# A change to a kernel

A Trainium2 kernel in raw Bass. Each change is traced through the code before it is run; then its result is given, and at the end why.

## The inputs

From the reference program:

~~~python
kernel_name = 'mk_rec_standalone_d1_rec_r8_f56a24'
_drawn_inputs = setup_inputs
def setup_inputs(seed: int=0):
    np.random.seed(seed)
    _w = jnp.asarray
    def _rec_inputs():
        import jax
        import jax.numpy as jnp
        _rk = jax.random.key(seed)
        r_users = jax.random.randint(jax.random.fold_in(_rk, 1), (1024,), 19, 49991, jnp.int32)
        return r_users
    r_users = _rec_inputs()
    def _L0_rec_setup():
        import jax, jax.numpy as jnp
        import numpy as np
        NUM_USERS = 6250
        NUM_ITEMS = 12500
        N_NODES = NUM_USERS + NUM_ITEMS
        NNZ = 250000
        LATENT = 64
        MINI = 16
        N_LAYERS = 3
        BATCH = 1024
        def _propagate(all_emb, rows, cols, vals):
            acc = all_emb
            x = all_emb
            for _ in range(N_LAYERS):
                x = jax.ops.segment_sum(vals[:, None] * x[cols], rows, num_segments=N_NODES)
                acc = acc + x
            return acc / (N_LAYERS + 1)
        def _upsample_nearest(x):
            idx = jnp.arange(LATENT) * MINI // LATENT
            return x[:, idx]
        key = jax.random.key(seed)
        ks = jax.random.split(key, 10)
        return {'emb_user': 0.1 * jax.random.normal(ks[0], (NUM_USERS, LATENT), jnp.float32), 'emb_item': 0.1 * jax.random.normal(ks[1], (NUM_ITEMS, LATENT), jnp.float32), 'bias_user': jnp.zeros((NUM_USERS, 1), jnp.float32), 'bias_item': jnp.zeros((NUM_ITEMS, 1), jnp.float32), 'mm_emb_user': 0.1 * jax.random.normal(ks[2], (NUM_USERS, MINI), jnp.float32), 'mm_emb_item': 0.1 * jax.random.normal(ks[3], (NUM_ITEMS, MINI), jnp.float32), 'graph_vals': jax.random.uniform(ks[4], (NNZ,), jnp.float32) / 32.0, 'users': jax.random.randint(ks[5], (BATCH,), 0, NUM_USERS, jnp.int32), 'graph_rows': jax.random.randint(ks[6], (NNZ,), 0, N_NODES, jnp.int32), 'graph_cols': jax.random.randint(ks[7], (NNZ,), 0, N_NODES, jnp.int32)}
    _L0_rec_all = _L0_rec_setup()
    _L0_rec_in = {k: v for k, v in _L0_rec_all.items() if k in ('emb_user', 'emb_item', 'bias_user', 'bias_item', 'mm_emb_user', 'mm_emb_item', 'graph_vals', 'graph_rows', 'graph_cols')}
    del _L0_rec_all
    return {'r_users': r_users, 'L0_rec_emb_user': _L0_rec_in['emb_user'], 'L0_rec_emb_item': _L0_rec_in['emb_item'], 'L0_rec_bias_user': _L0_rec_in['bias_user'], 'L0_rec_bias_item': _L0_rec_in['bias_item'], 'L0_rec_mm_emb_user': _L0_rec_in['mm_emb_user'], 'L0_rec_mm_emb_item': _L0_rec_in['mm_emb_item'], 'L0_rec_graph_vals': _L0_rec_in['graph_vals'], 'L0_rec_graph_rows': _L0_rec_in['graph_rows'], 'L0_rec_graph_cols': _L0_rec_in['graph_cols']}
def setup_inputs(seed=0):
    import zlib
    import numpy as np
    out = dict(_drawn_inputs(seed))
    spreads = {'L0_rec_bias_user': (0.0, 0.44), 'L0_rec_bias_item': (0.0, 0.1)}
    factors = {'L0_rec_emb_user': 8.0,
     'L0_rec_emb_item': 8.0,
     'L0_rec_mm_emb_user': 8.0,
     'L0_rec_mm_emb_item': 8.0,
     'L0_rec_graph_vals': 8.0}
    for name, (base, spread) in spreads.items():
        noise = np.random.default_rng([zlib.crc32(name.encode()), seed]).standard_normal(out[name].shape)
        drawn = base * np.exp(spread * noise) if base else spread * noise
        out[name] = jnp.asarray(drawn.astype(out[name].dtype))
    for name, factor in factors.items():
        out[name] = (out[name] * factor).astype(out[name].dtype)
    return out
~~~

## The kernel

This version passes the check below. Parts that the changes do not touch are left out, as marked.

~~~python
import itertools
from contextlib import ExitStack
import concourse.bass as bass
from concourse import mybir
FP32 = mybir.dt.float32
BF16 = mybir.dt.bfloat16
I32 = mybir.dt.int32
ALU = mybir.AluOpType
ACT = mybir.ActivationFunctionType
AX = mybir.AxisListType
P = 128
USERS, ITEMS, F, MINI = 6250, 12500, 64, 16
NODES = USERS + ITEMS
NNZ = 250000
BATCH = 1024
LAYERS = 3
TILES = -(-NODES // P)
LOG_N = 18
WIDE = (1 << LOG_N) // P
LOG_WIDE = LOG_N - 7
T = 1960
LAST_E = NNZ - (P - 1) * T
FILL_ROW = 255 * P
SENTINEL = -float(1 << 100)
SUPERS = -(-TILES // 2)
BLOCK = 4
CHUNK = P * BLOCK
RUNS = TILES + 2
PAD = BLOCK - 1
PER_SUPER = PAD * (RUNS - 1) + CHUNK - 1
REAL = -(-(NNZ + SUPERS * PER_SUPER) // CHUNK)
DUMMIES = REAL * CHUNK - NNZ
EXTRA = DUMMIES - SUPERS * PER_SUPER
NEVER = 1.0e6
HALF = 64
ROWS_M = 3 * HALF
MWIDE = 16 * ROWS_M
CHUNKS_M = 4 * ROWS_M
SKIP = CHUNKS_M - REAL
CH0 = SKIP // 8 * 8
CHUNKS = CHUNKS_M - CH0
BODIES = CHUNKS // 8
P0 = CH0 // 4
B_FIRST = (2 * HALF * 1024 - DUMMIES) // WIDE
B_EDGE = 2 * HALF * 1024 - DUMMIES - B_FIRST * WIDE
B_LEN = (HALF - B_FIRST) * WIDE
assert CH0 % 4 == 0 and BODIES * 8 == CHUNKS and 0 < B_EDGE < WIDE
PIECE_P = [(P0, HALF, HALF + P0), (HALF, 2 * HALF, 0), (2 * HALF, ROWS_M, 2 * HALF)]
UB = 64
MOST_BLOCKS = (NNZ + SUPERS * (PAD * TILES + PAD)) // BLOCK
UNITS = -(-(MOST_BLOCKS + TILES * UB) // UB)
IU = 8
ITERS = -(-UNITS // IU)
ITERS += ITERS % 2
UNITS = ITERS * IU
UCOLS = -(-UNITS // P)
POSTS = UNITS * UB
ROW = BLOCK * F + BLOCK // 2
HROW = ROW // 2
assert POSTS % P == 0 and (POSTS // P) % 4 == 0
HG = 14
HIST = T // HG
assert HIST * HG == T and HIST % 2 == 0
VALUES = TILES + 1
PASSES = [(k, [j for j in range(k - 1, -1, -1) if j >= 9] if k > LOG_WIDE else [],
           [j for j in range(k - 1, -1, -1) if j < 9 or k <= LOG_WIDE]) for k in range(1, LOG_N + 1)]
WITHIN = {7: 0, 8: 1, 2: 2, 3: 3, 4: 4, 5: 5, 6: 6, 0: 7, 1: 8, 9: 9, 10: 10}
UTILES = -(-USERS // P)
U_LANES = USERS - (UTILES - 1) * P
I_FIRST = UTILES * P - USERS
I_TILES = (NODES // P) - UTILES
I_LAST = NODES - (NODES // P) * P
PIECES = [(UTILES, UTILES + 12), (UTILES + 12, TILES), (0, UTILES)]
TOT_DONE = len(PIECES)
SPLIT = 21
SPLITS = TILES // SPLIT
assert SPLITS * SPLIT == TILES
PARTS = 3
XT = PARTS * F
NB = 500
MT = BATCH // P
def build(nc, users, emb_u, emb_i, bias_u, bias_i, mm_u, mm_i, vals, rows, cols, out):
    lanes_d = nc.dram_tensor("lanes_d", [1, CHUNKS_M * CHUNK], BF16)
    dummies_d = nc.dram_tensor("dummies_d", [1, B_LEN], I32)
    delta_d = nc.dram_tensor("delta_d", [1, SUPERS * RUNS], FP32)
    posts = nc.dram_tensor("posts", [POSTS + CHUNKS * P, ROW], FP32)
    bias_parts = nc.dram_tensor("bias_parts", [3, ITEMS], BF16)
    unit_map = nc.dram_tensor("unit_map", [P, UCOLS], I32)
    user_rows = nc.dram_tensor("user_rows", [P * UTILES, F], FP32)
    out_v = out.rearrange("(p m) n -> p m n", m=MT)
    posts_flat = posts.rearrange("r w -> (r w)")
    with ExitStack() as ctx:
        def sb(name, shape, dt):
            return ctx.enter_context(nc.sbuf_tensor(name, shape, dt))
        def sem(name):
            return ctx.enter_context(nc.semaphore(name))
# ... lines 97 to 99 left out
        ring = sb("ring", [P, 10400], FP32)
# ... lines 101 to 104 left out
        keys = [store[:, b * MWIDE:(b + 1) * MWIDE] for b in range(2)]
        loads = [store[:, (2 + b) * MWIDE:(3 + b) * MWIDE] for b in range(2)]
# ... lines 107 to 109 left out
        cols_i = total[:, T:2 * T].bitcast(I32)
# ... lines 111 to 116 left out
        bits_b = ring[:, 4400:4400 + T].bitcast(I32)
# ... lines 118 to 123 left out
        def table(a, n, rows_=SUPERS):
            return total[0:rows_, a:a + n]
        W = RUNS + 1
        cum, nom, start, taken = (table(a * 160, W) for a in range(4))
        start_i = table(640, W).bitcast(I32)
        incl, blocks, delta = (table(800 + a * 160, RUNS) for a in range(3))
        each, run_f, key_f = (table(1300 + a * 960, PER_SUPER) for a in range(3))
        key_n = table(4200, PER_SUPER).bitcast(I32)
        units, upto, base = (table(5200 + a * 160, TILES, P) for a in range(3))
        units_i = table(5700, TILES, P).bitcast(I32)
        below = total[:, 6000:6000 + UCOLS * TILES // 2].bitcast(BF16).rearrange("p (j t) -> p j t", t=TILES)
        b_raw = ring[:, 0:1024]
        b_keys = ring[:, 1024:2048]
        bits_m = total[:, 0:MWIDE].bitcast(I32)
        lanes_b = total[:, MWIDE:MWIDE + MWIDE // 2].bitcast(BF16)
        bits_l = total[:, 2 * MWIDE:3 * MWIDE].bitcast(I32)
        vals_m = sb("vals_m", [P, CHUNKS, BLOCK], FP32)
        lanes_m = sb("lanes_m", [P, CHUNKS, BLOCK], BF16)
        dest_m = sb("dest_m", [P, CHUNKS], I32)
        super_x = sb("super_x", [1, CHUNKS], I32)
        unit_off = ring[0:1, 3000:3000 + P * UCOLS].bitcast(I32)
        slot_off = sb("slot_off", [1, P * UCOLS], I32)
        first_off = sb("first_off", [1, P * UCOLS // IU], I32)
        idx = [ring[:, h * 1024:(h + 1) * 1024].bitcast(BF16) for h in range(2)]
        xt = [ring[:, 2048 + s * XT:2048 + (s + 1) * XT].bitcast(BF16) for s in range(4)]
        hot = [ring[:, 2816 + s * CHUNK:2816 + (s + 1) * CHUNK].bitcast(BF16).rearrange("p (k e) -> p k e", k=2) for s in range(4)]
# ... lines 150 to 211 left out
        psum = ctx.enter_context(nc.psum_tensor("psum", [P, 8, 512], FP32))
# ... lines 213 to 216 left out
        masks = [psum[:, 2 * b:2 * b + 2, :].rearrange("p a c -> p (a c)").bitcast(I32) for b in range(2)]
# ... lines 218 to 232 left out
        s_above = sem("s_above")
        s_blocks = sem("s_blocks")
        s_perrow = sem("s_perrow")
        s_dkeys = sem("s_dkeys")
        s_dkout = sem("s_dkout")
        s_bload = sem("s_bload")
        s_bkeys = sem("s_bkeys")
        s_delta = sem("s_delta")
        s_deltad = sem("s_deltad")
        s_key = sem("s_key")
        s_flip = sem("s_flip")
        s_mask = sem("s_mask")
        s_load = sem("s_load")
        s_ahead = sem("s_ahead")
        s_lturn = sem("s_lturn")
        s_turned = sem("s_turned")
        s_novals = sem("s_novals")
        s_lanes = sem("s_lanes")
        s_lanesd = sem("s_lanesd")
        s_decoded = sem("s_decoded")
        s_uword = sem("s_uword")
        s_umap = sem("s_umap")
        s_uoff = sem("s_uoff")
        s_x1 = sem("s_x1")
        s_xr = sem("s_xr")
# ... lines 258 to 308 left out
        def piece_of(n):
            return max(k + 1 for k, (a, b) in enumerate(PIECES) for _, t, m in batches[n] if t < b and a < t + m)
        def width(n):
            return sum(k for _, _, k in batches[n]) * P
        def pair(of, bit, way):
            at = WITHIN[bit] if way == 1 or bit < LOG_WIDE else bit - LOG_WIDE
            v = of[:, 0:WIDE].rearrange("p (a w c) -> p a w c", w=2, c=1 << at)
            return [v[:, :, 0, :]], [v[:, :, 1, :]]
        def merged(of, bit, way):
            if way == 2 and bit == 10:
                cuts = ((0, WIDE, WIDE // 2), (WIDE, MWIDE, HALF))
            elif way == 2:
                cuts = ((0, MWIDE, 512 if bit == 9 else 1 << (bit - LOG_WIDE)),)
            else:
                cuts = ((0, MWIDE, 1 << WITHIN[bit]),)
            views = [of[:, a:b].rearrange("p (a w c) -> p a w c", w=2, c=c) for a, b, c in cuts]
            return [v[:, :, 0, :] for v in views], [v[:, :, 1, :] for v in views]
        def group(of, g):
            if g == 2:
                return [of[:, WIDE:MWIDE].rearrange("p (k o s) -> p o k s", o=2, s=HALF)]
            return [of[:, 0:WIDE].rearrange("p (o k s) -> p o k s", o=2, s=P)[:, :, :, g * HALF:(g + 1) * HALF]]
        def by_row(of, p):
            if p == 2 * HALF:
                return of[:, WIDE:MWIDE].rearrange("p (k o s) -> p s o k", o=2, s=HALF)
            s, n = (HALF + P0, HALF - P0) if p == P0 else (0, HALF)
            return of[:, 0:WIDE].rearrange("p (o k s) -> p s o k", o=2, s=P)[:, s:s + n, :, :]
        MSTEPS_HIGH = [16, 15, 14, 13, 12, 11, 10, 9]
        MSTEPS_LOW = [8, 7, 6, 5, 4, 3, 2, 1, 0]
        TURNS = 2 * (LOG_N - LOG_WIDE)
        SORT_STEPS = sum(len(a) + len(b) for _, a, b in PASSES)
        KEY_SORTED = SORT_STEPS + 4 * TURNS
        KEY_M1 = KEY_SORTED + 6
        KEY_HIGH = KEY_M1 + 2 + len(MSTEPS_HIGH)
        KEY_M2 = KEY_HIGH + 6
        KEY_LOW = KEY_M2 + len(MSTEPS_LOW)
        KEY_M3 = KEY_LOW + 6
        LOAD_HIGH = SORT_STEPS + 2 + len(MSTEPS_HIGH)
        LOAD_LOW = LOAD_HIGH + len(MSTEPS_LOW)
        LT_M1 = 4 * TURNS + 4
        LT_M2 = LT_M1 + 6
        LT_M3 = LT_M2 + 6
        TN_M1 = 8 * TURNS
        TN_M2 = TN_M1 + 10
        TN_M3 = TN_M2 + 12
        AT_SORTED = (SORT_STEPS + TURNS) % 2
        AT_M1 = 1 - AT_SORTED
        AT_HIGH = (AT_M1 + 1 + len(MSTEPS_HIGH)) % 2
        AT_M2 = 1 - AT_HIGH
        AT_LOW = (AT_M2 + len(MSTEPS_LOW)) % 2
        AT_M3 = 1 - AT_LOW
        AHEADS = SORT_STEPS + 1 + len(MSTEPS_HIGH) + len(MSTEPS_LOW)
        block = ctx.enter_context(nc.Block())
        @block.sync
        def _(sp):
# ... lines 363 to 365 left out
            sp.wait_ge(s_blank, 2)
            sp.dma_start(cols_i[0:P - 1, :], cols[0:(P - 1) * T].rearrange("(p t) -> p t", t=T)).then_inc(s_cols, 16)
            sp.dma_start(cols_i[P - 1:P, 0:LAST_E], cols[(P - 1) * T:NNZ].rearrange("(p t) -> p t", p=1)).then_inc(s_cols, 16)
            sp.wait_ge(s_blank, 4)
            for dst, ue, ie, s in ((new3, emb_u, emb_i, s_emb), (mini, mm_u, mm_i, s_mini)):
# ... lines 371 to 443 left out
        def _(act):
# ... lines 445 to 447 left out
            act.dma_start(bias_f[:, :], bias_i.rearrange("(p n) -> p n", p=125)).then_inc(s_bias, 16)
            act.dma_start(who[:, :], users.rearrange("(p m) -> p m", m=MT)).then_inc(s_who, 16)
            steps = turns = at = 0
            def ahead():
                if steps:
                    act.wait_ge(s_load, steps)
                else:
                    act.wait_ge(s_vals, 32)
                    act.wait_ge(s_blank, 4)
                if turns:
                    act.wait_ge(s_lturn, 4 * turns)
                nc.scalar.activation(loads[1 - at][:, 0:WIDE], loads[at][:, 0:WIDE], ACT.Copy).then_inc(s_ahead, 1)
            def bring():
                act.wait_ge(s_load, steps)
                for b in range(4):
                    act.wait_ge(s_turned, 8 * turns + 4 + b + 1)
                    nc.scalar.activation(loads[1 - at][:, b * 512:(b + 1) * 512], psum[:, 4 + b, :],
                                         ACT.Copy).then_inc(s_lturn, 1)
            for k, second_way, first_way in PASSES:
                if second_way:
                    bring()
                    turns, at = turns + 1, 1 - at
                    for j in second_way:
                        ahead()
                        steps, at = steps + 1, 1 - at
                    bring()
                    turns, at = turns + 1, 1 - at
                for j in first_way:
                    ahead()
                    steps, at = steps + 1, 1 - at
            act.wait_ge(s_load, SORT_STEPS)
            for b in range(4):
                act.wait_ge(s_turned, TN_M1 + 6 + b + 1)
                nc.scalar.activation(loads[AT_M1][:, b * 512:(b + 1) * 512], psum[:, 6 + b % 2, :], ACT.Copy).then_inc(s_lturn, 1)
            def ahead_m(n, at):
                act.wait_ge(s_load, n)
                nc.scalar.activation(loads[1 - at], loads[at], ACT.Copy).then_inc(s_ahead, 1)
            act.wait_ge(s_novals, 1)
            act.wait_ge(s_lturn, LT_M1)
            ahead_m(SORT_STEPS, AT_M1)
            for n in range(len(MSTEPS_HIGH)):
                ahead_m(SORT_STEPS + 2 + n, (AT_M1 + 1 + n) % 2)
            act.wait_ge(s_load, LOAD_HIGH)
            for b in range(6):
                act.wait_ge(s_turned, TN_M2 + 6 + b + 1)
                nc.scalar.activation(loads[AT_M2][:, b * 512:(b + 1) * 512], psum[:, 6 + b % 2, :], ACT.Copy).then_inc(s_lturn, 1)
            act.wait_ge(s_lturn, LT_M2)
            for n in range(len(MSTEPS_LOW)):
                ahead_m(LOAD_HIGH + n, (AT_M2 + n) % 2)
            act.wait_ge(s_load, LOAD_LOW)
            for b in range(6):
                act.wait_ge(s_turned, TN_M3 + 6 + b + 1)
                nc.scalar.activation(loads[AT_M3][:, b * 512:(b + 1) * 512], psum[:, 6 + b % 2, :], ACT.Copy).then_inc(s_lturn, 1)
            act.wait_ge(s_decoded, 1)
            act.wait_ge(s_x0, 1)
            act.wait_ge(s_zeroed, 64)
            def cast_one(layer, q):
                a, b = q * SPLIT, (q + 1) * SPLIT
                nc.scalar.activation(xparts[:, a:b, 0, :], new3[:, a:b, :], ACT.Copy).then_inc(s_x1, 1)
            def cast_two(layer, q):
                a, b = q * SPLIT, (q + 1) * SPLIT
                act.wait_ge(s_xr, layer * SPLITS + q + 1)
                nc.scalar.activation(xparts[:, a:b, 1, :], rest[q % 2], ACT.Copy).then_inc(s_x2, 1)
# ... lines 511 to 530 left out
            def stage(n):
                act.wait_ge(s_tot, TOT_DONE - len(PIECES) + piece_of(n))
                if n >= 2:
                    act.wait_ge(s_it, n - 1)
                for q, t, k in batches[n]:
                    last = nc.scalar.activation(
                        istage[:, n % 2, q:q + k, :, :],
                        total[:, t * F:(t + k) * F].rearrange("p (t o f) -> p t o f", t=k, o=1).broadcast_to([P, k, 2, F]),
                        ACT.Copy, scale=1.0 / (LAYERS + 1))
                last.then_inc(s_stage, 1)
            def second(n):
                act.wait_ge(s_rest1, n + 1)
                w = width(n)
                if n >= 2:
                    act.wait_ge(s_placed, n - 1)
                nc.scalar.activation(part2[:, n % 2, 0:w], rest1[:, n % 2, 0:w], ACT.Copy).then_inc(s_part2, 1)
# ... lines 547 to 563 left out
            def rate(j, first):
                for m in range(MT):
                    act.wait_ge(s_rate, j * MT + (m + 1))
                    if not first:
                        act.wait_ge(s_out[m], j * 16)
                    nc.scalar.activation(rated[:, m, :], psum[:, m, 0:NB], ACT.Sigmoid,
                                         bias=who_bias[:, m:m + 1]).then_inc(s_sig, 1)
# ... lines 571 to 573 left out
        @block.gpsimd
        def _(pool):
            pool.iota(iota_i[:, :], pattern=[[1, RUNS]], base=0, channel_multiplier=0).then_inc(s_const, 1)
            pool.iota(lane_i[:, :], pattern=[[1, 1]], base=0, channel_multiplier=1).then_inc(s_const, 1)
            pool.iota(unit_no[:, :], pattern=[[1, UCOLS]], base=0, channel_multiplier=UCOLS).then_inc(s_const, 1)
            pool.iota(nom_i[:, 0:RUNS], pattern=[[PAD, RUNS]], base=0, channel_multiplier=PER_SUPER).then_inc(s_const, 1)
            pool.iota(nom_i[:, RUNS:RUNS + 1], pattern=[[1, 1]], base=PER_SUPER, channel_multiplier=PER_SUPER).then_inc(s_const, 1)
            pool.iota(each_i, pattern=[[1, PER_SUPER]], base=0, channel_multiplier=PER_SUPER).then_inc(s_const, 1)
            pool.iota(run_i.rearrange("p (r e) -> p r e", e=PAD), pattern=[[1, RUNS - 1], [0, PAD]], base=256,
                      channel_multiplier=256).then_inc(s_const, 1)
            pool.memset(edge_f, SENTINEL).then_inc(s_const, 1)
            pool.memset(blank, 0.0).then_inc(s_const, 1)
            pool.wait_ge(s_bkeys, 1)
            pool.iota(order_i, pattern=[[P, CHUNKS]], base=(CH0 - SKIP) * P, channel_multiplier=0).then_inc(s_orders, 1)
            pool.wait_ge(s_zeroed, 64)
            for layer in range(LAYERS):
                done = layer * CHUNKS
                pool.wait_ge(s_taken, (layer + 1) * SPLITS)
                pool.wait_ge(s_x3, (layer + 1) * SPLITS)
                pool.memset(new[:, :], 0.0).then_inc(s_clean, 1)
                with pool.Fori(0, BODIES) as i:
                    for n in range(8):
                        h, c = n // 4, n % 4
                        pool.wait_ge(s_msg, i * 8 + (done + n + 9))
                        pool.sem_inc(s_pace, 1)
                        pool.indirect_dma_start(
                            out=posts[:, :], out_offset=bass.IndirectOffsetOnAxis(ap=dring[:, h, c:c + 1], axis=0),
                            in_=msg[:, n, :], in_offset=None).then_inc(s_scat[h], 16)
            pool.wait_ge(s_whoidx, 1)
            for m in range(MT):
                pool.indirect_dma_start(
                    out=who_bias[:, m:m + 1], out_offset=None, in_=bias_u[:, :],
                    in_offset=bass.IndirectOffsetOnAxis(ap=who_i[:, 0, m:m + 1], axis=0)).then_inc(s_whobias, 16)
            pool.wait_ge(s_urows, 16)
            for m in range(MT):
                pool.indirect_dma_start(
# ... lines 610 to 612 left out
        def _(dve):
            chain = [0]
            def link(ins):
                chain[0] += 1
                ins.then_inc(s_dve, 1)
                dve.wait_ge(s_dve, chain[0])
            nc.vector.memset(rows_i[96:P, LAST_E:T], FILL_ROW).then_inc(s_blank, 1)
            nc.vector.memset(cols_i[96:P, LAST_E:T], 0).then_inc(s_blank, 1)
            nc.vector.memset(loads[0][:, T:WIDE], 0.0)
            nc.vector.memset(loads[0][96:P, LAST_E:T], 0.0).then_inc(s_blank, 1)
            nc.vector.memset(new3[:, TILES - 1, :], 0.0)
            nc.vector.memset(mini[:, TILES - 1, :], 0.0).then_inc(s_blank, 1)
# ... lines 625 to 660 left out
            def hot_group(i, s, first):
                if not first:
                    dve.wait_ge(s_hotused, i * 2 + (s - 1))
                of = [b[:, bass.ds(i * (2 * HG) + s * HG, HG)].rearrange("p (o c) -> p o c", o=1) for b in (col_b, row_b)]
                split = SUPERS * HG
                nc.vector.tensor_tensor(hots[s][:, 0:split].rearrange("p (v c) -> p v c", c=HG), of[0].broadcast_to([P, SUPERS, HG]),
                                        value_no[:, 0:SUPERS, :], ALU.is_equal)
                nc.vector.tensor_tensor(hots[s][:, split:split + VALUES * HG].rearrange("p (v c) -> p v c", c=HG), of[1].broadcast_to([P, VALUES, HG]),
                                        value_no[:, :, :], ALU.is_equal).then_inc(s_hot, 1)
            for s in range(2):
                hot_group(0, s, True)
            with dve.Fori(1, HIST // 2) as i:
                for s in range(2):
                    hot_group(i, s, False)
            dve.wait_ge(s_hot, HIST)
            key_i = keys[0].bitcast(I32)
            real = key_i[:, 0:T]
            link(nc.vector.tensor_scalar(bits_b, cols_i, 256.0, None, ALU.add))
            nc.vector.tensor_scalar(real, bits_b, 8, 23, ALU.logical_shift_right, ALU.logical_shift_left)
            nc.vector.tensor_scalar(bits_b, bits_b, 255, 7, ALU.bitwise_and, ALU.logical_shift_left)
            link(nc.vector.tensor_scalar(bits_a, rows_i, float(P), None, ALU.add))
            link(nc.vector.tensor_tensor(real, real, bits_b, ALU.bitwise_or))
            nc.vector.tensor_scalar(bits_b, bits_a, 7, 15, ALU.logical_shift_right, ALU.logical_shift_left)
            link(nc.vector.tensor_scalar(bits_a, bits_a, P - 1, None, ALU.bitwise_and))
            link(nc.vector.tensor_tensor(bits_a, bits_a, bits_b, ALU.bitwise_or))
            link(nc.vector.tensor_tensor(real, real, bits_a, ALU.bitwise_or))
            nc.vector.memset(keys[0][:, T:WIDE], SENTINEL)
            dve.wait_ge(s_emb, 16 * 5)
            dve.wait_ge(s_mini, 16 * 5)
            new4 = new[:, 0:TILES * F].rearrange("p (t r) -> p t r", r=F // MINI)
            small = mini.rearrange("p t (f o) -> p (t f) o", o=1)
            nc.vector.tensor_tensor(new4, new4, small.broadcast_to([P, TILES * MINI, F // MINI]), ALU.add).then_inc(s_x0, 1)
            dve.wait_ge(s_hotused, HIST)
            link(nc.vector.memset(incl, 0.0))
# ... lines 695 to 712 left out
            link(nc.vector.tensor_tensor(taken[:, RUNS:W], taken[:, RUNS:W], late[0:SUPERS, :], ALU.add))
            nc.vector.tensor_scalar(blocks[:, 0:TILES], blocks[:, 0:TILES], 1.0 / BLOCK, None, ALU.mult).then_inc(s_blocks, 1)
            body = PAD * (RUNS - 1)
            nc.vector.tensor_tensor(key_f[:, 0:body].rearrange("p (r e) -> p r e", e=PAD),
# ... lines 717 to 739 left out
            nc.vector.tensor_scalar(unit_word[:, :], unit_tile[:, :], float(TILES - 1), float(F),
                                    ALU.min, ALU.mult).then_inc(s_uword, 1)
            dve.wait_ge(s_who, 16)
            link(nc.vector.tensor_copy(who_f[:, 0, :], who[:, :]))
# ... lines 744 to 748 left out
            nc.vector.scalar_tensor_tensor(who_i[:, 3, :], who_i[:, 1, :], float(UTILES), who_i[:, 2, :],
                                           ALU.mult, ALU.add).then_inc(s_whoidx, 1)
            dve.wait_ge(s_bias, 16)
            link(nc.vector.tensor_copy(bias_p[:, 0, :], bias_f[:, :]))
            link(nc.vector.tensor_tensor(bias_r[:, :], bias_f[:, :], bias_p[:, 0, :], ALU.subtract))
            link(nc.vector.tensor_copy(bias_p[:, 1, :], bias_r[:, :]))
            nc.vector.tensor_tensor(bias_p[:, 2, :], bias_r[:, :], bias_p[:, 1, :], ALU.subtract).then_inc(s_biasp, 1)
            steps = turns = at = 0
            def flips(k):
                of = keys[at][:, 0:WIDE]
                if k == 1:
                    v = pair(of, 1, 1)[1][0]
                    link(nc.vector.tensor_scalar(v, v, -1.0, None, ALU.mult))
                elif k <= LOG_WIDE - 1:
                    s, t = sorted((WITHIN[k - 1], WITHIN[k]))
                    v = of.rearrange("p (a w b v c) -> p a w b v c", w=2, v=2, c=1 << s, b=1 << (t - s - 1))
                    nc.vector.tensor_scalar(v[:, :, 0, :, 1, :], v[:, :, 0, :, 1, :], -1.0, None, ALU.mult)
                    link(nc.vector.tensor_scalar(v[:, :, 1, :, 0, :], v[:, :, 1, :, 0, :], -1.0, None, ALU.mult))
                elif k == LOG_WIDE:
                    one, two = of[:, 0:WIDE // 2], of[:, WIDE // 2:WIDE]
                    nc.vector.tensor_scalar(one, one, turn[:, 7:8], None, ALU.mult)
                    link(nc.vector.tensor_scalar(two, two, back[:, 0:1], None, ALU.mult))
                elif k < LOG_N:
                    nc.vector.tensor_scalar(of, of, turn[:, k - LOG_WIDE - 1:k - LOG_WIDE], None, ALU.mult).then_inc(s_flip, 1)
                else:
                    nc.vector.tensor_scalar(of, of, back[:, 1:2], None, ALU.mult).then_inc(s_flip, 1)
            def compare(n, keyed, low, high, low_to, high_to, mask, inplace=False):
                if n:
                    dve.wait_ge(s_key, keyed)
                if n >= 2:
                    dve.wait_ge(s_load, n - 1)
                for a, b, m in zip(low, high, mask):
                    last = nc.vector.tensor_tensor(m, a, b, ALU.is_gt)
                last.then_inc(s_mask, 1)
                for a, b, to in zip(low, high, low_to):
                    last = nc.vector.tensor_tensor(to, a, b, ALU.min)
                if inplace:
                    link(last)
                for a, b, to in zip(low, high, high_to):
                    last = nc.vector.tensor_tensor(to, a, b, ALU.max)
                last.then_inc(s_key, 1)
            def follow(n, aheads, low_v, high_v, low_vto, high_vto, mask):
                dve.wait_ge(s_mask, n + 1)
                dve.wait_ge(s_ahead, aheads)
                for v, to, m in zip(high_v, low_vto, mask):
                    nc.vector.copy_predicated(to, m, v)
                for v, to, m in zip(low_v, high_vto, mask):
                    last = nc.vector.copy_predicated(to, m, v)
                last.then_inc(s_load, 1)
            def step(j, way):
                low, high = pair(keys[at], j, way)
                mask = [masks[steps % 2].rearrange("p (a c) -> p a c", c=low[0].shape[2])]
                compare(steps, steps + 4 * turns, low, high, *pair(keys[1 - at], j, way), mask)
                follow(steps, steps + 1, *pair(loads[at], j, way), *pair(loads[1 - at], j, way), mask)
            def bring():
                for b in range(4):
                    dve.wait_ge(s_turned, 8 * turns + b + 1)
                    nc.vector.tensor_copy(keys[1 - at][:, b * 512:(b + 1) * 512], psum[:, 4 + b, :]).then_inc(s_key, 1)
            dve.wait_ge(s_vals, 32)
            for k, second_way, first_way in PASSES:
                if steps:
                    dve.wait_ge(s_key, steps + 4 * turns)
                flips(k)
                if second_way:
                    bring()
                    turns, at = turns + 1, 1 - at
                    for j in second_way:
                        step(j, 2)
                        steps, at = steps + 1, 1 - at
                    bring()
                    turns, at = turns + 1, 1 - at
                for j in first_way:
                    step(j, 1)
                    steps, at = steps + 1, 1 - at
            dve.wait_ge(s_bload, 32)
            for q in range(2):
                last = nc.vector.tensor_copy(b_keys[:, q * 512:(q + 1) * 512].rearrange("p (b l h) -> p b l h", b=BLOCK, h=4),
                                             b_raw[:, q * 512:(q + 1) * 512].rearrange("p (h l b) -> p b l h", h=4, b=BLOCK))
            last.then_inc(s_bkeys, 1)
            dve.wait_ge(s_load, SORT_STEPS)
            nc.vector.memset(loads[AT_M1][:, WIDE:MWIDE], 0.0).then_inc(s_novals, 1)
            for b in range(6):
                dve.wait_ge(s_turned, TN_M1 + b + 1)
                of, to = psum[:, 6 + b % 2, :], keys[AT_M1][:, b * 512:(b + 1) * 512]
                nc.vector.tensor_scalar(to, of, -1.0 if b < 4 else 1.0, None, ALU.mult).then_inc(s_key, 1)
            a, b = AT_M1, 1 - AT_M1
            n = SORT_STEPS
            mask = [mmasks[n % 2][:, 0:16 * HALF].rearrange("p (o k s) -> p o k s", o=2, s=HALF)]
            compare(n, KEY_M1, group(keys[a], 1), group(keys[a], 2), group(keys[b], 1), group(keys[b], 2), mask)
            follow(n, n + 1, group(loads[a], 1), group(loads[a], 2), group(loads[b], 1), group(loads[b], 2), mask)
            n += 1
            mask = [mmasks[n % 2][:, 0:16 * HALF].rearrange("p (o k s) -> p o k s", o=2, s=HALF)]
            compare(n, KEY_M1 + 1, group(keys[a], 0), group(keys[b], 2), group(keys[b], 0), group(keys[b], 2), mask, True)
            dve.wait_ge(s_mask, n + 1)
            dve.wait_ge(s_load, n)
            link(nc.vector.copy_predicated(group(loads[b], 0)[0], mask[0], group(loads[b], 2)[0]))
            nc.vector.copy_predicated(group(loads[b], 2)[0], mask[0], group(loads[a], 0)[0]).then_inc(s_load, 1)
            n += 1
            def merge(n, j, way, keyed, at):
                low, high = merged(keys[at], j, way)
                at_m = itertools.accumulate([0] + [v.shape[1] * v.shape[2] for v in low])
                mask = [mmasks[n % 2][:, a:a + v.shape[1] * v.shape[2]].rearrange("p (a c) -> p a c", c=v.shape[2])
                        for a, v in zip(at_m, low)]
                compare(n, keyed, low, high, *merged(keys[1 - at], j, way), mask)
                follow(n, n, *merged(loads[at], j, way), *merged(loads[1 - at], j, way), mask)
# ... lines 854 to 856 left out
            for b in range(6):
                dve.wait_ge(s_turned, TN_M2 + b + 1)
                nc.vector.tensor_copy(keys[AT_M2][:, b * 512:(b + 1) * 512], psum[:, 6 + b % 2, :]).then_inc(s_key, 1)
            for q, j in enumerate(MSTEPS_LOW):
                merge(n, j, 1, KEY_M2 + q, (AT_M2 + q) % 2)
                n += 1
            dve.wait_ge(s_key, KEY_LOW)
            link(nc.vector.tensor_scalar(bits_m, keys[AT_LOW].bitcast(I32), 7, 255, ALU.logical_shift_right, ALU.bitwise_and))
            nc.vector.tensor_copy(lanes_b, bits_m).then_inc(s_lanes, 1)
            for b in range(6):
                dve.wait_ge(s_turned, TN_M3 + b + 1)
                nc.vector.tensor_copy(keys[AT_M3][:, b * 512:(b + 1) * 512], psum[:, 6 + b % 2, :]).then_inc(s_key, 1)
            dve.wait_ge(s_key, KEY_M3)
            dve.wait_ge(s_lturn, LT_M3)
            dve.wait_ge(s_lanes, 1)
# ... lines 872 to 904 left out
            nc.vector.tensor_tensor(slot_off[:, :].rearrange("o (i u) -> o i u", u=IU), offs,
                                    offs[:, :, 0:1].broadcast_to([1, P * UCOLS // IU, IU]), ALU.subtract).then_inc(s_slots, 1)
            dve.wait_ge(s_slots, 1)
            def keep_rest(layer, q):
                a, b = q * SPLIT, (q + 1) * SPLIT
                dve.wait_ge(s_x1, layer * SPLITS + q + 1)
                if q >= 2:
                    dve.wait_ge(s_x3, layer * SPLITS + q - 1)
                nc.vector.tensor_tensor(rest[q % 2], new3[:, a:b, :], xparts[:, a:b, 0, :], ALU.subtract).then_inc(s_xr, 1)
                if layer == 0:
                    nc.vector.tensor_copy(total3[:, a:b, :], new3[:, a:b, :]).then_inc(s_taken, 1)
                else:
                    nc.vector.tensor_tensor(total3[:, a:b, :], total3[:, a:b, :], new3[:, a:b, :], ALU.add).then_inc(s_taken, 1)
            def third_part(layer, q):
                a, b = q * SPLIT, (q + 1) * SPLIT
                dve.wait_ge(s_x2, layer * SPLITS + q + 1)
                dve.wait_ge(s_xr, layer * SPLITS + q + 1)
                nc.vector.tensor_tensor(xparts[:, a:b, 2, :], rest[q % 2], xparts[:, a:b, 1, :], ALU.subtract).then_inc(s_x3, 1)
            for layer in range(LAYERS):
                done = layer * CHUNKS
# ... lines 925 to 931 left out
                def send(i, first):
                    for h in range(2):
# ... lines 934 to 938 left out
                        for c in range(4):
# ... lines 940 to 948 left out
                            if layer == 0:
# ... lines 950 to 952 left out
                                nc.vector.scalar_tensor_tensor(picked[:, c, :], iota_r[:, :], rring[:, h, c:c + 1], drows[:, c, :],
                                                               ALU.is_equal, ALU.mult, accum_out=found[:, h, c:c + 1]).then_inc(s_drused, 1)
                        dve.wait_ge(s_msg, i * 8 + (done + h * 4 + 4))
                        if not first:
                            dve.wait_ge(s_scat[h], i * 64 + layer * BODIES * 64)
                        if layer == 0:
                            dve.wait_ge(s_drused, i * 8 + (h * 4 + 8))
                            nc.vector.tensor_tensor(dring[:, h, :], found[:, h, :], order_m[:, bass.ds(i * 8 + h * 4, 4)], ALU.add).then_inc(s_placing, 1)
                            dve.wait_ge(s_placing, i * 2 + (h + 1))
                            nc.vector.tensor_copy(dest_m[:, bass.ds(i * 8 + h * 4, 4)], dring[:, h, :])
# ... lines 963 to 973 left out
                def prepare(i, s):
                    it = layer * ITERS + s
                    dve.wait_ge(s_got[s], i * 16 + (layer * ITERS // 2 + 1) * 16)
                    dve.wait_ge(s_unit, i * 2 + (it + 1))
                    nc.vector.tensor_tensor(less[s], got[s][:, :, 0:2 * F], got_high[s], ALU.subtract).then_inc(s_r1, 1)
                    for q in range(2):
                        nc.vector.tensor_tensor(spread[s][:, q, :, :].rearrange("p l (u e) -> p l u e", e=2),
                                                lanes_t[s][:, 4 * q:4 * q + 4, :].rearrange("p (o u) e -> p o u e", o=1).broadcast_to([P, P, 4, 2]),
                                                wide_lane[:, :, :].rearrange("p l (u e) -> p l u e", e=2), ALU.is_equal).then_inc(s_spread, 1)
                    dve.wait_ge(s_r1, i * 2 + (it + 3))
                    nc.vector.tensor_tensor(rests[s], less[s], less_high[s], ALU.subtract).then_inc(s_p3, 1)
                def add(i, s, at_t):
                    it = layer * ITERS + s
                    dve.wait_ge(s_unit, i * 2 + (it + 3))
                    dve.wait_ge(s_add, i * 2 + (it + 2))
                    tiles = new[:, bass.ds(at_t, IU * F)]
                    nc.vector.tensor_tensor(tiles, tiles, psum[:, s % 2, :], ALU.add).then_inc(s_add, 1)
                def tiles_at(first, n):
                    return nc.values_load_multi_w_load_instructions(
                        first_off[0:1, bass.ds(first, n)], engines=(mybir.EngineType.DVE,), min_val=0,
                        max_val=(TILES - 1) * F, skip_runtime_bounds_check_because="the chip clamps each to (TILES - 1) * F above")[1]
# ... lines 995 to 1005 left out
            for a, b in PIECES:
                nc.vector.tensor_tensor(total[:, a * F:b * F], total[:, a * F:b * F], new[:, a * F:b * F],
                                        ALU.add).then_inc(s_tot, 1)
            dve.wait_ge(s_tot, TOT_DONE)
            nc.vector.memset(u3b[F:F + 3, :], 1.0)
            def third(n):
                dve.wait_ge(s_part2, n + 1)
                for c, a, w in columns[n]:
                    nc.vector.tensor_copy(items_12[F:P, a:a + w], part2[F:P, n % 2, c:c + w])
                    last = nc.vector.tensor_tensor(items_33[:, a:a + w], rest1[:, n % 2, c:c + w],
                                                   part2[:, n % 2, c:c + w], ALU.subtract)
                last.then_inc(s_part3, 1)
                dve.wait_ge(s_part3, n + 1)
                for c, a, w in columns[n]:
                    last = nc.vector.tensor_copy(items_3b[0:F, a:a + w], items_33[0:F, a:a + w])
                last.then_inc(s_placed, 1)
# ... lines 1022 to 1040 left out
        def _(pe):
# ... lines 1042 to 1052 left out
            pe.wait_ge(s_sums, 1)
            pe.matmul(above, earlier[0:SUPERS, :], incl[:, TILES - 1:TILES], start=True, stop=True).then_inc(s_above, 1)
            pe.wait_ge(s_blocks, 1)
            pe.matmul(ahead_p, earlier[0:SUPERS, :], blocks[:, 0:TILES], start=True, stop=True)
            pe.matmul(per_tile, ones_f[0:SUPERS, :], blocks[:, 0:TILES], start=True, stop=True).then_inc(s_perrow, 1)
            steps = turns = at = 0
            def carry():
                pe.wait_ge(s_key, steps + 4 * turns)
                for b in range(8):
                    of = (keys if b < 4 else loads)[at]
                    if b == 4:
                        pe.wait_ge(s_load, steps)
                        if turns:
                            pe.wait_ge(s_lturn, 4 * turns)
                    if b >= 4:
                        pe.wait_ge(s_key, steps + 4 * turns + b - 4 + 1)
                    for q in range(4):
                        last = pe.transpose(psum[:, 4 + b % 4, q * P:(q + 1) * P],
                                            of[:, (b * 4 + q) % 16 * P:((b * 4 + q) % 16 + 1) * P], ident[:, :])
                    last.then_inc(s_turned, 1)
            for k, second_way, first_way in PASSES:
# ... lines 1074 to 1081 left out
                for j in first_way:
                    steps, at = steps + 1, 1 - at
            def room(b, key_from, keyed, load_from):
                if b >= 2:
                    if b - 2 < keyed:
                        pe.wait_ge(s_key, key_from + b - 1)
                    else:
                        pe.wait_ge(s_lturn, load_from + b - 2 - keyed + 1)
            def flat_turn(of, b, q):
                n = 4 * b + q
                return of[:, n * P:(n + 1) * P]
            pe.wait_ge(s_key, KEY_SORTED)
            pe.wait_ge(s_bkeys, 1)
            for b in range(10):
                room(b, KEY_SORTED, 6, 4 * TURNS)
                if b == 6:
                    pe.wait_ge(s_load, SORT_STEPS)
                    pe.wait_ge(s_lturn, 4 * TURNS)
                for q in range(4):
# ... lines 1101 to 1107 left out
                last.then_inc(s_turned, 1)
            pe.wait_ge(s_key, KEY_HIGH)
            for b in range(12):
                room(b, KEY_HIGH, 6, LT_M1)
                if b == 6:
                    pe.wait_ge(s_load, LOAD_HIGH)
                for q in range(4):
                    last = pe.transpose(psum[:, 6 + b % 2, q * P:(q + 1) * P],
                                        flat_turn((keys if b < 6 else loads)[AT_HIGH], b % 6, q), ident[:, :])
                last.then_inc(s_turned, 1)
            pe.wait_ge(s_key, KEY_LOW)
            for b in range(12):
                room(b, KEY_LOW, 6, LT_M2)
                if b == 6:
                    pe.wait_ge(s_load, LOAD_LOW)
                for q in range(4):
                    last = pe.transpose(psum[:, 6 + b % 2, q * P:(q + 1) * P],
# ... lines 1125 to 1180 left out
            last.then_inc(s_ut, 1)
            pe.wait_ge(s_placed, len(batches))
            pe.wait_ge(s_u, 1)
            pe.wait_ge(s_biast, 16)
            with pe.Fori(0, ITEMS // NB) as j:
                cols_j = bass.ds(j * NB, NB)
                for m in range(MT):
# ... lines 1188 to 1192 left out
                    pe.matmul(of, u12[:, rows_m], items_33[:, cols_j], start=False, stop=False)
                    pe.matmul(of, u3b[0:F + 3, rows_m], items_3b[0:F + 3, cols_j], start=False, stop=True).then_inc(s_rate, 1)
_INS = ["r_users", "L0_rec_emb_user", "L0_rec_emb_item", "L0_rec_bias_user", "L0_rec_bias_item",
        "L0_rec_mm_emb_user", "L0_rec_mm_emb_item", "L0_rec_graph_vals", "L0_rec_graph_rows",
        "L0_rec_graph_cols"]
def kernel(**inputs):
# ... lines 1199 to 1204 left out
    for name in _INS:
# ... lines 1206 to 1209 left out
        args.append(nc.dram_tensor(name, a.shape, _mybir.dt.from_np(a.dtype), kind="ExternalInput").ap())
    args.append(nc.dram_tensor("out", (BATCH, ITEMS), _mybir.dt.float32, kind="ExternalOutput").ap())
# ... lines 1212 to 1215 left out
~~~

## The check

Each version is built for the chip and then run in the instruction-level simulator with its race detector on. The run must end, and the outputs must be finite and agree with the reference within bounds. A version can fail by a data race, a semaphore race, a deadlock, NaN or inf, wrong values, a read of memory that it has not written, or a refusal by the build. The simulator fills memory that was never written with NaN and refuses most reads of bytes that still belong to an earlier tile.

## Change 1, to the kernel above

~~~diff
--- before.py
+++ after.py
@@ -21,6 +21,7 @@
 T = 1960
 LAST_E = NNZ - (P - 1) * T
 FILL_ROW = 255 * P
+LIFT = 24
 SENTINEL = -float(1 << 100)
 SUPERS = -(-TILES // 2)
 BLOCK = 4
@@ -134,6 +135,7 @@
         below = total[:, 6000:6000 + UCOLS * TILES // 2].bitcast(BF16).rearrange("p (j t) -> p j t", t=TILES)
         b_raw = ring[:, 0:1024]
         b_keys = ring[:, 1024:2048]
+        greater = [ring[:, 4000 + b * 1024:5024 + b * 1024] for b in range(2)]
         bits_m = total[:, 0:MWIDE].bitcast(I32)
         lanes_b = total[:, MWIDE:MWIDE + MWIDE // 2].bitcast(BF16)
         bits_l = total[:, 2 * MWIDE:3 * MWIDE].bitcast(I32)
@@ -242,6 +244,8 @@
         s_key = sem("s_key")
         s_flip = sem("s_flip")
         s_mask = sem("s_mask")
+        s_flipped = sem("s_flipped")
+        s_greater = sem("s_greater")
         s_load = sem("s_load")
         s_ahead = sem("s_ahead")
         s_lturn = sem("s_lturn")
@@ -336,6 +340,11 @@
         MSTEPS_LOW = [8, 7, 6, 5, 4, 3, 2, 1, 0]
         TURNS = 2 * (LOG_N - LOG_WIDE)
         SORT_STEPS = sum(len(a) + len(b) for _, a, b in PASSES)
+        STRETCHES = [(sum(len(b) for k, a, b in PASSES if not a), True)]
+        for k, second_way, first_way in PASSES:
+            if second_way:
+                STRETCHES += [(len(second_way), True), (len(first_way), k < LOG_N)]
+        assert sum(n for n, _ in STRETCHES) == SORT_STEPS
         KEY_SORTED = SORT_STEPS + 4 * TURNS
         KEY_M1 = KEY_SORTED + 6
         KEY_HIGH = KEY_M1 + 2 + len(MSTEPS_HIGH)
@@ -457,24 +466,27 @@
                 if turns:
                     act.wait_ge(s_lturn, 4 * turns)
                 nc.scalar.activation(loads[1 - at][:, 0:WIDE], loads[at][:, 0:WIDE], ACT.Copy).then_inc(s_ahead, 1)
+            def mask_of(n):
+                act.wait_ge(s_greater, n + 1)
+                if n >= 2:
+                    act.wait_ge(s_load, n - 1)
+                nc.scalar.activation(masks[n % 2].bitcast(FP32), greater[n % 2], ACT.Relu).then_inc(s_mask, 1)
             def bring():
                 act.wait_ge(s_load, steps)
                 for b in range(4):
                     act.wait_ge(s_turned, 8 * turns + 4 + b + 1)
                     nc.scalar.activation(loads[1 - at][:, b * 512:(b + 1) * 512], psum[:, 4 + b, :],
                                          ACT.Copy).then_inc(s_lturn, 1)
-            for k, second_way, first_way in PASSES:
-                if second_way:
+            for count, turn_after in STRETCHES:
+                mask_of(steps)
+                for n in range(count):
+                    ahead()
+                    steps, at = steps + 1, 1 - at
+                    if n + 1 < count:
+                        mask_of(steps)
+                if turn_after:
                     bring()
                     turns, at = turns + 1, 1 - at
-                    for j in second_way:
-                        ahead()
-                        steps, at = steps + 1, 1 - at
-                    bring()
-                    turns, at = turns + 1, 1 - at
-                for j in first_way:
-                    ahead()
-                    steps, at = steps + 1, 1 - at
             act.wait_ge(s_load, SORT_STEPS)
             for b in range(4):
                 act.wait_ge(s_turned, TN_M1 + 6 + b + 1)
@@ -583,6 +595,27 @@
                       channel_multiplier=256).then_inc(s_const, 1)
             pool.memset(edge_f, SENTINEL).then_inc(s_const, 1)
             pool.memset(blank, 0.0).then_inc(s_const, 1)
+            steps = turns = at = 0
+            def greater_of(j, way):
+                low, high = pair(keys[at], j, way)
+                if steps:
+                    pool.wait_ge(s_key, steps + 4 * turns)
+                if steps >= 2:
+                    pool.wait_ge(s_mask, steps - 1)
+                nc.gpsimd.tensor_tensor(greater[steps % 2].rearrange("p (a c) -> p a c", c=low[0].shape[2]), low[0], high[0],
+                                        ALU.subtract).then_inc(s_greater, 1)
+            for k, second_way, first_way in PASSES:
+                if second_way:
+                    turns, at = turns + 1, 1 - at
+                    for j in second_way:
+                        greater_of(j, 2)
+                        steps, at = steps + 1, 1 - at
+                    turns, at = turns + 1, 1 - at
+                else:
+                    pool.wait_ge(s_flipped, k)
+                for j in first_way:
+                    greater_of(j, 1)
+                    steps, at = steps + 1, 1 - at
             pool.wait_ge(s_bkeys, 1)
             pool.iota(order_i, pattern=[[P, CHUNKS]], base=(CH0 - SKIP) * P, channel_multiplier=0).then_inc(s_orders, 1)
             pool.wait_ge(s_zeroed, 64)
@@ -675,7 +708,7 @@
             dve.wait_ge(s_hot, HIST)
             key_i = keys[0].bitcast(I32)
             real = key_i[:, 0:T]
-            link(nc.vector.tensor_scalar(bits_b, cols_i, 256.0, None, ALU.add))
+            link(nc.vector.tensor_scalar(bits_b, cols_i, 256.0 * (1 + LIFT), None, ALU.add))
             nc.vector.tensor_scalar(real, bits_b, 8, 23, ALU.logical_shift_right, ALU.logical_shift_left)
             nc.vector.tensor_scalar(bits_b, bits_b, 255, 7, ALU.bitwise_and, ALU.logical_shift_left)
             link(nc.vector.tensor_scalar(bits_a, rows_i, float(P), None, ALU.add))
@@ -795,11 +828,23 @@
                 for v, to, m in zip(low_v, high_vto, mask):
                     last = nc.vector.copy_predicated(to, m, v)
                 last.then_inc(s_load, 1)
+            def order_keys(n, keyed, low, high, low_to, high_to):
+                if n:
+                    dve.wait_ge(s_key, keyed)
+                    dve.wait_ge(s_greater, n)
+                nc.vector.tensor_tensor(low_to[0], low[0], high[0], ALU.min)
+                nc.vector.tensor_tensor(high_to[0], low[0], high[0], ALU.max).then_inc(s_key, 1)
+            late_step = []
+            def carry():
+                for n, j, way, frm in late_step:
+                    low, high = pair(loads[frm], j, way)
+                    mask = [masks[n % 2].rearrange("p (a c) -> p a c", c=low[0].shape[2])]
+                    follow(n, n + 1, low, high, *pair(loads[1 - frm], j, way), mask)
+                late_step.clear()
             def step(j, way):
-                low, high = pair(keys[at], j, way)
-                mask = [masks[steps % 2].rearrange("p (a c) -> p a c", c=low[0].shape[2])]
-                compare(steps, steps + 4 * turns, low, high, *pair(keys[1 - at], j, way), mask)
-                follow(steps, steps + 1, *pair(loads[at], j, way), *pair(loads[1 - at], j, way), mask)
+                order_keys(steps, steps + 4 * turns, *pair(keys[at], j, way), *pair(keys[1 - at], j, way))
+                carry()
+                late_step.append((steps, j, way, at))
             def bring():
                 for b in range(4):
                     dve.wait_ge(s_turned, 8 * turns + b + 1)
@@ -810,16 +855,21 @@
                     dve.wait_ge(s_key, steps + 4 * turns)
                 flips(k)
                 if second_way:
+                    carry()
                     bring()
                     turns, at = turns + 1, 1 - at
                     for j in second_way:
                         step(j, 2)
                         steps, at = steps + 1, 1 - at
+                    carry()
                     bring()
                     turns, at = turns + 1, 1 - at
+                else:
+                    dve.sem_inc(s_flipped, 1)
                 for j in first_way:
                     step(j, 1)
                     steps, at = steps + 1, 1 - at
+            carry()
             dve.wait_ge(s_bload, 32)
             for q in range(2):
                 last = nc.vector.tensor_copy(b_keys[:, q * 512:(q + 1) * 512].rearrange("p (b l h) -> p b l h", b=BLOCK, h=4),
@@ -830,7 +880,7 @@
             for b in range(6):
                 dve.wait_ge(s_turned, TN_M1 + b + 1)
                 of, to = psum[:, 6 + b % 2, :], keys[AT_M1][:, b * 512:(b + 1) * 512]
-                nc.vector.tensor_scalar(to, of, -1.0 if b < 4 else 1.0, None, ALU.mult).then_inc(s_key, 1)
+                nc.vector.tensor_scalar(to, of, -1.0 / (1 << LIFT) if b < 4 else 1.0, None, ALU.mult).then_inc(s_key, 1)
             a, b = AT_M1, 1 - AT_M1
             n = SORT_STEPS
             mask = [mmasks[n % 2][:, 0:16 * HALF].rearrange("p (o k s) -> p o k s", o=2, s=HALF)]
~~~

### Trace

1. Hunks in order.
 - `LIFT = 24` is added.
 - `greater` gives two ring views, columns 4000:5024 and 5024:6048.
 - Semaphores `s_flipped` and `s_greater` are added.
 - `STRETCHES` is a list of (steps, turn after).
 - ACT: `mask_of` writes `masks[n % 2]` in PSUM with Relu, and the loops follow `STRETCHES`.
 - Pool: `greater_of` subtracts key halves into `greater`.
 - Key build: the column add is 256*(1+LIFT).
 - DVE: `order_keys` has no mask write, and `follow` runs one step late through `late_step` and `carry`. `sem_inc(s_flipped)` is added where there is no second way.
 - Sorted keys are scaled by -2^-24 for `b < 4`.

2. Key values. Column 0 gives 6400 >> 8 = 25, and column 18749 gives 25149 >> 8 = 98, so exponent fields are 25 to 98, all finite. Filler rows give 255*128+128 = 32768, >>7 = 256, <<15 = bit 23. That bit is OR-ed into the exponent. Before, 1|1 = 1; now the filler column is 0, so 25|1 = 25. Since 24 is even, the filler key keeps its place, and rescaling returns exponent 1 exactly.

3. Does the difference vanish? At exponent 25 one ulp is 2^(25-127-23) = 2^-125, above the smallest normal 2^-126. Every unequal pair thus yields a normal difference of the right sign. With unlifted keys it would have been subnormal; `LIFT` is for that. Sentinels at ±2^100 reach at most 2^101. Equal keys yield +0.

4. Scaling back. -2^-24 is a power of two, so exponents 25..98 become 1..74, as the unlifted dummy keys use. Sentinels of the sorted part become magnitude 2^76 instead of 2^100; real keys lie below 2^-52, so sentinels stay extreme. Dummies with `edge_f` keep 2^100, but both sorts of sentinel have zero mantissa and zero load, so their mutual order carries no value. Exponent field 203 versus 227 in the decode (partly left out): both exceed 74 supers, and the printed lines show no equality test on a sentinel.

5. Mask content. `masks[n % 2].bitcast(FP32)` is [P, 1024], `greater` is [P, 1024]. Relu of a positive normal has nonzero bits, of a negative or zero gives 0. `copy_predicated` reads those bits as I32. A 4-byte ACT write to PSUM is legal, and Relu is a filler function in every table set by the Trainium skill on ScalarE. Pool touches only SBUF: `keys` and `ring`. The view `(a c)` with `c=low[0].shape[2]` is the same in `greater_of` and in `carry`.

6. Key hazards between Pool and DVE. Step n reads `keys[at]`, writes `keys[1-at]`. Within a stretch, greater n-1 reads what order n overwrites; `wait_ge(s_greater, n)` covers greaters 0..n-1. Step 1 waits 1, step 66 waits 66. Greater n waits `s_key` ≥ n + 4*turns, so its input is written.

7. Are flips seen by Pool? For k = 1..11, Pool waits `s_flipped` ≥ k. The increment is a sequencer action, which alone would not follow engine completion, but each such flip ends in `link`, which waits on `s_dve`. For k = 11 the `one` op precedes the linked `two` on the same FIFO engine. The flipped buffer is `keys[at]`, while the last greater read the other one. For k ≥ 12 the flip goes through `s_flip`, PE and `bring`, and Pool's `turns` has risen by one, so its wait includes the four `bring` increments.

8. Does `bring` overwrite keys that Pool still reads? `bring` writes the buffer greater n-1 reads, and its own waits are only `s_turned`. Before both brings `carry()` runs: follow n-1 waits `s_mask` ≥ n, and mask n-1 waited `s_greater` ≥ n. That chain orders the write. The same chain precedes the `TN_M1` copies through the last `carry()`.

9. Mask buffers. ACT writes `masks[n % 2]` after `s_load` ≥ n-1, i.e. follow n-2 done; DVE may be reading the other mask. Even masks use banks 0-1, odd ones 2-3, transposes 4-7, so even masks, odd masks and transposes share no bank. Pool rewrites `greater[n % 2]` after `s_mask` ≥ n-1, so mask n-2 has consumed it. The first mask follows `s_flipped`, behind DVE's earlier PSUM work. Later, `compare` increments `s_mask` from DVE, after `follow` of the last step has already observed all ACT increments.

10. Load buffers. Ahead n waits `s_load` ≥ n, and follow n waits `s_ahead` ≥ n+1 and `s_mask` ≥ n+1. Its `frm` is stored with the step, so the late call uses the right buffer. After a turn ACT has waited `s_turned` for all four load banks and `s_lturn` before the next ahead. DVE reaches loads only through that ahead.

11. Cycle check. ACT order in a stretch: mask 0, ahead 0, mask 1, ahead 1. DVE order: order 0, order 1, follow 0, order 2, follow 1. Order 1 needs greater 0 only. Mask 1 needs greater 1, which needs order 0. Ahead 1 needs follow 0, which needs mask 0, ahead 0 and order 1. Middle: mask 66 would need a turn; the first stretch has 66 steps, so ACT stops after ahead 65, DVE runs follow 65, PE transposes, ACT brings, then mask 66. Last: stretches are 66, then (3,9) up to (9,9); turns are 1+7+6 = 14 = `TURNS`, and the final one has no turn. All waits resolve. Pool's `s_bkeys` wait comes after its greaters, and DVE reaches it after the sort.

12. Ring space. `bits_b` 4400:6360 is finished before the key pass by linked ops. `b_raw`, `b_keys` end at 2048. `unit_off`, `xt` and `hot` belong to later phases, after the sort. Views in the omitted lines (for instance `blank` or `edge_f`) could matter; one overlapping 4400:6048 with long life would already meet the `bits_b` writes. Only 4000:4400 is without such evidence. No SBUF is added; two semaphores are, and the total cannot be formed.

13. Weighing. The riskiest new access is Pool's read of keys before `bring`, closed by `carry()` and `act.wait_ge(s_greater, n + 1)`. Remaining risk is a hidden ring view and the sentinel decode. The printed lines point to a pass.

Verdict before the run: it passes the check (chance of passing: 80 in 100).

### Result

The version failed with a data race.

~~~text
RaceCondition: Single-core race (core 0)
WRITE(ring) without proper synchronization with prior op WRITE(ring) that updates s_uoff to 16, but this WRITE only waited on s_uoff >= 0. The prior op is SDMA packets on HWDGE queue of SP (qSPDynamicHW) engines 0 (#18 on engine 0).
Prior Instruction I-77 :  SP DMACopy wait:S[s_umap]>=16 out=[dt.int32@ring_set+3000:[[10400, 1], [1, 1280]]] in=[dt.int32@unit_map_set:[[1280, 1], [1, 1280]]] queue=qSPDynamicHW mode=Copy oob_is_err=True cce_op=AluOpType.bypass single_packet=False ant_dge_precooked=True  update:S[s_uoff]+=16
Current Instruction I-2189 :  PL TensorTensor wait:S[s_flipped]>=1 out=[dt.float32@ring_set+4000:[[10400, 128], [1, 1024]]] in=[dt.float32@store_set:[[14208, 128], [256, 8], [1, 128]], dt.float32@store_set+128:[[14208, 128], [256, 8], [1, 128]]] op=AluOpType.subtract  update:S[s_greater]++1
~~~

## Trying a fix

The message names two writes of `ring`: SP's copy of `unit_map` into columns 3000 to 4280 of partition 0, and Pool's first subtract into columns 4000 to 5024. `unit_off` spans `P * UCOLS` = 1280 words from 3000, so the new `greater[0]` takes its last 280. Step 12 counted `unit_off` among the later phases. The copy waits only for `s_umap`, likely following `s_uword`, which DVE raises before the sort; Pool's `s_flipped` wait counts nothing from SP. A wait on `s_uoff` would only let the subtract destroy offsets that are likely read after the sort. The `greater` line must therefore move. Starting at 4312, two views of 1024 columns end at 6360, exactly where `bits_b` ends. Both buffers move together.

~~~diff
--- before.py
+++ after.py
@@ -136,5 +136,5 @@
         b_raw = ring[:, 0:1024]
         b_keys = ring[:, 1024:2048]
-        greater = [ring[:, 4000 + b * 1024:5024 + b * 1024] for b in range(2)]
+        greater = [ring[:, 4312 + b * 1024:5336 + b * 1024] for b in range(2)]
         bits_m = total[:, 0:MWIDE].bitcast(I32)
         lanes_b = total[:, MWIDE:MWIDE + MWIDE // 2].bitcast(BF16)
~~~

The buffers become 4312:5336 and 5336:6360, clear of `unit_off` ending at 4280 and of `b_raw` and `b_keys` below 2048. Columns 4400:6360 held `bits_b`, finished before `s_flipped`. Sizes, waits and the space total do not change. Left open are columns 4312:4400, a left-out view first filled during the sort, and a fault in the delayed load step or the sentinel decode that this race hid. A pass is more likely than not. Chance of passing: 74 in 100.

The patched version passed the check.

The run confirms that moving both `greater` buffers to 4312:6360 removes the reported race and that outputs agree with the reference; it was not run on a chip. The patch cures the fault by separating the bytes, adds no wait and gives up no part of the change. Columns 4312:4400 lie outside every printed `ring` view of that phase, so choosing them rested partly on left-out lines. No run tested the lifted keys or the delayed load step alone.

## Why change 1 failed

Two views that share bytes and hold different data must be live at different times, with every use of one's data ordered before the next write of the other; the message shows two writes without that order. Before the change, the printed lines of the sort used no `ring` scratch in `unit_off`'s columns, so its DMA could run beside the sort.

A chip has the same overlap and missing wait. A DMA that lands late can replace differences before ACT reads them. One that lands early has its last offsets overwritten. `slot_off` is computed only after the sort, from `offs`, whose definition is left out, so that second damage is likely, and it was not run.

The trace in hindsight. Step 12 went wrong: it dated `unit_off` after the sort without finding who fills it or adding up its end.

The printed constants give that end: MOST_BLOCKS is 70714, UNITS 1264 and UCOLS 10. The printed `then_inc(s_uword, 1)` stands in front of the sort loop, and the names `s_uword`, `s_umap`, `s_uoff` suggest a chain that starts there. The DMA's own lines are left out, yet the overlap and the early source were both visible.

The step also named 4000:4400 as the only stretch without evidence and treated it as a risk of a hidden view, while the colliding view was printed. Its argument from `bits_b`, whose writes end before the key passes, covers only 4400:6048, and there only a view already live while `bits_b` is written, not one first filled later. Step 13 carried the error on: it left only a hidden `ring` view and the sentinel decode as risks and said that the printed lines point to a pass, though they show the overlap.

The key and mask ordering of steps 6 to 11 is not contradicted: the patched version keeps those lines.

To carry over. When scratch is placed in a shared buffer, compute the numeric start and end of every view of that buffer, and date each view from the producer that first fills it, DMA chains included, to its last reader.
